# A change to a kernel

A Trainium2 kernel in raw Bass. Each change is traced through the code before it is run; then its result is given, and at the end why.

## The inputs

From the reference program:

~~~python
kernel_name = 'mk_recurrent_d2_jaxref_r8_3ac51d'
~~~

The reference program's inputs, by name, type and shape:

~~~text
L0_attn_x: float32 [8, 512, 128]
L0_attn_W: float32 [128, 384]
L0_attn_b: float32 [384]
L0_ffn_ln_g: float32 [128]
L0_ffn_ln_b: float32 [128]
L0_ffn_aw1: float32 [128, 512]
L0_ffn_ab1: float32 [512]
L0_ffn_aw2: float32 [512, 128]
L0_ffn_ab2: float32 [128]
L0_ffn_gate_w: float32 [128, 6]
L0_ffn_gate_b: float32 [6]
L0_ffn_ew1: float32 [6, 128, 256]
L0_ffn_eb1: float32 [6, 256]
L0_ffn_ew2: float32 [6, 256, 128]
L0_ffn_eb2: float32 [6, 128]
L0_ffn_gens: float32 [4, 128, 128]
L0_ffn_gc_w: float32 [256, 1]
L0_ffn_gc_b: float32 [1]
L1_attn_Mq: float32 [128, 512]
L1_attn_Mk: float32 [128, 512]
L1_attn_Mv: float32 [128, 128]
L1_ffn_Wg: float32 [128, 8]
L1_ffn_bg: float32 [8]
L1_ffn_W1: float32 [8, 128, 512]
L1_ffn_b1: float32 [8, 512]
L1_ffn_W2: float32 [8, 512, 128]
L1_ffn_b2: float32 [8, 128]
~~~

## The kernel

This version passes the check below. Parts that the changes do not touch are left out, as marked.

~~~python
from contextlib import ExitStack
import concourse.bass as bass
from concourse import mybir
F32 = mybir.dt.float32
F32R = mybir.dt.float32r
ALU = mybir.AluOpType
ACT = mybir.ActivationFunctionType
AX = mybir.AxisListType
P = 128
EPS = 1e-5
BIG = 3.0e38
TAYLOR = 12
SQUARE = 4
def recurrent_d2_kernel(nc, x, W, b, ln_g, ln_b, aw1, ab1, aw2, ab2, gate_w, gate_b, ew1, eb1, ew2, eb2,
                        gens, gc_w, gc_b, Mq, Mk, Mv, Wg, bg, W1, b1, W2, b2, out):
    B, T, D = x.shape
    TT = T // P
    NT = B * TT
    AC = aw1.shape[1] // P
    E0, H0 = ew1.shape[0], ew1.shape[2]
    EC = H0 // P
    E1, H1 = W1.shape[0], W1.shape[2]
    HC = H1 // P
    G = gens.shape[0]
    HEADS = 8
    KS = Mq.shape[1] // HEADS
    HT = T // HEADS
    VD = D // HEADS
    SC0 = float(D) ** -0.5
    SC1 = float(KS) ** -0.5
# ... lines 31 to 35 left out
    with ExitStack() as ctx:
        def sb(name, shape, dt=F32):
            return ctx.enter_context(nc.sbuf_tensor(name, shape, dt))
        early = ctx.enter_context(ExitStack())
        def sbe(name, shape, dt=F32):
            return early.enter_context(nc.sbuf_tensor(name, shape, dt))
        def sem(name):
            return ctx.enter_context(nc.semaphore(name))
        x_all = sb("x_all", [P, NT, D])
        ident = sb("ident", [P, P])
        cols = sb("cols", [P, ROWS])
        mq_d = sb("mq_d", [P, HEADS, 2, KS])
        mk_d = sb("mk_d", [P, HEADS, 2, KS])
        mv = sb("mv", [P, D])
# ... lines 50 to 52 left out
        xn_all = sb("xn_all", [P, NT, D])
        xn2T = sb("xn2T", [P, B * T])
# ... lines 55 to 65 stand in the diff
        w_qkv = sbe("w_qkv", [P, 3 * D])
        bv_bc = sbe("bv_bc", [P, D])
# ... lines 68 to 86 left out
        bn = sbe("bn", [P, NT, 6])
# ... lines 88 to 91 left out
        psum = [ctx.enter_context(nc.psum_tensor(f"bank{i}", [P, T], F32)) for i in range(8)]
        ld_x = [sem(f"ld_x{i}") for i in range(B)]
        ld_w = sem("ld_w")
        ld_late = sem("ld_late")
# ... lines 96 to 99 left out
        N_LD, N_LATE = 16 * 20, 16 * 10
# ... lines 101 to 111 left out
        def _(sp):
# ... lines 113 to 147 left out
        def _(pool):
# ... lines 149 to 156 left out
            pool.affine_select(out=ident[:, :], in_=ident[:, :], compare_op=ALU.not_equal, fill=1.0,
                               base=0, pattern=[[-1, P]], channel_multiplier=1).then_inc(cst, 1)
            pool.affine_select(out=cmask[:, :], in_=cmask[:, :], compare_op=ALU.is_ge, fill=-9.0e15,
                               base=0, pattern=[[-1, P]], channel_multiplier=1).then_inc(cst, 1)
# ... lines 161 to 175 left out
        def _(pe):
# ... lines 177 to 216 left out
        def _(dve):
# ... lines 218 to 300 left out
        def _(pool):
# ... lines 302 to 312 left out
        def _(pe):
# ... lines 314 to 371 left out
        def _(act):
# ... lines 373 to 376 left out
            with act.Fori(0, LOOPS) as i:
                for par in range(2):
# ... lines 379 to 387 left out
                    for t in range(TT):
# ... lines 389 to 391 left out
                        act.activation(pr[t % 2][:, 0:(t + 1) * P], psum[4 + t % 2][:, 0:(t + 1) * P], ACT.Exp,
                                       bias=nm0[:, t % 2:t % 2 + 1], scale=1.0,
                                       accum_out=z0[:, t % 2:t % 2 + 1]).then_inc(a_p, 1)
        @blk.vector
        def _(dve):
# ... lines 397 to 404 left out
            with dve.Fori(0, LOOPS) as i:
                for par in range(2):
# ... lines 407 to 415 left out
                    dve.tensor_scalar(xn2T[:, bass.ds(bt * T, T)], psum[1][:, :], col(ROW_G), col(ROW_LB),
                                      ALU.mult, ALU.add).then_inc(a_x2T, 1)
                    dve.wait_ge(a_qkv, bt * 3 + 3)
                    dve.tensor_tensor(va[par][:, :, :], psum[2][:, :].rearrange("p (t d) -> p t d", t=TT),
                                      bv_bc[:, :].unsqueeze(1).broadcast_to([P, TT, D]), ALU.add).then_inc(a_v, 1)
                    def top(t):
                        s = psum[4 + t % 2]
                        dve.wait_ge(a_s, bt * TT + t + 1)
                        dve.tensor_tensor(s[:, t * P:(t + 1) * P], s[:, t * P:(t + 1) * P], cmask[:, :],
                                          ALU.add).then_inc(a_dm, 1)
# ... lines 426 to 429 left out
                    def store_turned(t):
# ... lines 431 to 433 left out
                        dve.reciprocal(rz0[:, t % 2:t % 2 + 1], z0[:, t % 2:t % 2 + 1]).then_inc(a_rz, 1)
                    def store_values(t):
                        dve.wait_ge(a_rz, bt * TT + t + 3)
                        dve.wait_ge(a_o, bt * TT + t + 3)
                        dve.tensor_scalar(s_all[:, bass.ds(bt * TT + t, 1), :].rearrange("p a d -> p (a d)"),
                                          psum[VBANK[t % 2]][:, 0:P], rz0[:, t % 2:t % 2 + 1], None,
                                          ALU.mult).then_inc(a_os, 1)
# ... lines 441 to 453 left out
        def _(sp):
            sp.sem_inc(a_keep, 2)
            sp.sem_inc(a_o, 2)
# ... lines 457 to 459 left out
        hid = [sbe(f"hid{i}", [P, T]) for i in range(NU)]
        lg = sbe("lg", [P, TT, E1])
        lg0, oh1, oh2, tie, wf = (sbe(n, [P, TT, E0]) for n in ("lg0", "oh1", "oh2", "tie", "wf"))
# ... lines 463 to 468 stand in the diff
        f_dm = sem("f_dm")
        f_th = sem("f_th")
# ... lines 471 to 491 left out
        f_lg3 = sem("f_lg3")
        f_lgs3 = sem("f_lgs3")
        f_s3 = sem("f_s3")
# ... lines 495 to 497 left out
        mm3, mt3, ve3, r3 = (sbe(n, [P, TT]) for n in ("mm3", "mt3", "ve3", "r3"))
        bn3 = sbe("bn3", [P, TT, 6])
# ... lines 500 to 505 stand in the diff
                pool.wait_ge(f_xs3, bt + 1)
                pool.tensor_copy(xn_all[:, bass.ds(bt * TT, TT), :], xs3[:, :, :]).then_inc(f_k3, 1)
        @blk.tensor
        def _(pe):
            pe.wait_ge(a_os, B * TT + 2)
            pe.wait_ge(a_x2T, B + 1)
            pe.wait_ge(ld_late, N_LATE)
            def next_T(bt):
                pe.wait_ge(f_xs3, bt + 1)
                pe.wait_ge(f_ba, bt + 2)
                for t in range(TT):
                    mm = pe.transpose(psum[7][:, t * P:(t + 1) * P], xs3[:, t, :], ident[:, :])
                mm.then_inc(f_T3, 1)
            def next_scores(bt):
                pe.wait_ge(f_Ts3, bt + 1)
                pe.matmul(psum[7][0:E1, :], wg[:, :], xn2T[:, bass.ds(bt * T, T)], start=True, stop=True)\
                  .then_inc(f_lg3, 1)
            def next_turn(bt):
                pe.wait_ge(f_lgs3, bt + 1)
                for t in range(TT):
                    mm = pe.transpose(psum[7][:, t * P:(t + 1) * P], lgT3[:, t * P:(t + 1) * P], ident[:, :])
                mm.then_inc(f_lg3, 1)
            def batch_products(bt, follow):
# ... lines 529 to 534 left out
                def down(n):
                    pe.wait_ge(f_h, bt * CH + n + 1 + NU)
                    if n < AC:
                        dst, w, first, last = psum[4], w_a2[:, n, :], n == 0, n == AC - 1
                        if first:
                            pe.wait_ge(f_ab, bt + 1)
                    else:
                        e, c = (n - AC) // EC, (n - AC) % EC
                        dst, w, first, last = psum[5 + e % 2], w_e2[:, n - AC, :], c == 0, c == EC - 1
# ... lines 544 to 550 left out
                pe.wait_ge(f_s3, bt + 1)
# ... lines 552 to 584 left out
        def _(act):
# ... lines 586 to 596 left out
            def chunks(bt, follow):
                for n in range(CH):
                    act.wait_ge(f_up, bt * CH + n + 1)
                    act.wait_ge(f_dn, bt * CH + n + 1)
                    act.activation(hid[n % NU][:, :], psum[n % NU][:, :], ACT.Gelu,
                                   bias=col((ROW_AB1 if n < AC else ROW_EB1 - AC) + n), scale=1.0).then_inc(f_h, 1)
# ... lines 603 to 618 left out
        def _(dve):
# ... lines 620 to 644 left out
            def finish(bt, step):
# ... lines 646 to 654 left out
                for t in range(TT):
                    ins = dve.bn_stats(bn3[:, t, :], xt(t))
                step(ins)
                dve.memset(ve3[:, TT // 2:TT], EPS)
                for t in range(TT):
                    ins = dve.bn_aggr(mv3[:, t, :], bn3[:, t, :])
                step(ins)
                dve.tensor_tensor(ve3[:, :], ve3[:, :], mv3[:, :, 1], ALU.add).then_inc(f_v3, 1)
            def next_norm(bt):
# ... lines 664 to 667 left out
                for t in range(TT):
                    ins = dve.tensor_scalar(xs3[:, t, :], xt(t), mv3[:, t, 0:1], r3[:, t:t + 1],
# ... lines 670 to 686 left out
            def batch_steps(bt, base, follow):
# ... lines 688 to 716 left out
                def take_expert(e):
# ... lines 718 to 720 left out
                    for t in range(TT):
                        y = psum[5 + e % 2][:, t * P:(t + 1) * P]
                        if e:
                            ins = dve.scalar_tensor_tensor(acc[:, t, :], y, wf[:, t, e:e + 1], acc[:, t, :],
                                                           ALU.mult, ALU.add)
                        else:
                            ins = dve.tensor_scalar(acc[:, t, :], y, wf[:, t, 0:1], None, ALU.mult)
# ... lines 728 to 730 left out
                dve.tensor_tensor(abel[:, :, :], psum[4][:, :].rearrange("p (t d) -> p t d", t=TT),
                                  ab2_bc[:, :].unsqueeze(1).broadcast_to([P, TT, D]), ALU.add).then_inc(f_ab, 1)
# ... lines 733 to 735 left out
                dve.tensor_tensor(acc[:, :, :], acc[:, :, :], psum[7][:, :].rearrange("p (t d) -> p t d", t=TT),
                                  ALU.add).then_inc(f_ba, 1)
# ... lines 738 to 752 left out
                step(dve.tensor_tensor(tb[:, :, :], acc[:, :, :], abel[:, :, :], ALU.subtract))
                dve.tensor_reduce(gz[:, :], ta[:, :, :], AX.X, ALU.add).then_inc(f_gz, 1)
# ... lines 755 to 757 left out
            with dve.Fori(1, B) as bt:
                assert batch_steps(bt, bt * per + (first - per), True) == per
            step, _ = chain(first + (B - 1) * per)
# ... lines 761 to 766 left out
        NB = -(-(NT + E1 - 1) // 3) * 3
        BB = NB // 3
        x_sorted = nc.dram_tensor("x_sorted", [NB * P, D], F32).ap()
        y_sorted = nc.dram_tensor("y_sorted", [NB * P, D], F32).ap()
        b1_bc = sb("b1_bc", [P, E1, H1])
        b2_bc = sb("b2_bc", [P, E1, D])
        zero = sb("zero", [P, D])
        tri = sb("tri", [P, P])
# ... lines 775 to 789 stand in the diff
        t_cst = sem("t_cst")
        t_z = sem("t_z")
        t_mm = sem("t_mm")
        t_c = sem("t_c")
# ... lines 794 to 813 stand in the diff
        xg = [row(0), row(1)]
        xgT = row(2)
        ys = [row(3), row(4)]
        hs, hT = row(5, HC), row(5 + HC, HC)
        yg, th3, ob = (part(5 + 2 * HC + i * TT, TT) for i in range(3))
        slot_b = sb("slot_b", [P, TT], mybir.dt.uint32)
# ... lines 820 to 825 stand in the diff
        n_s = sem("n_s")
        n_mx = sem("n_mx")
        n_e = sem("n_e")
# ... lines 829 to 834 stand in the diff
        m_Ts = sem("m_Ts")
        m_up = sem("m_up")
        m_hs = sem("m_hs")
        m_hT = sem("m_hT")
        m_h = sem("m_h")
# ... lines 840 to 843 left out
        g_y = sem("g_y")
        g_th = sem("g_th")
# ... lines 846 to 867 stand in the diff
            turns.setdefault(AT[j] - 2, []).append((j, XT))
            turns.setdefault(AT[j], []).append((j, UP))
            turns.setdefault((AT + [TURNS - 2])[j + 1] + 1, []).append((j, DN))
            turns.setdefault(AT[j] + 2, []).append((j, HTR))
# ... lines 872 to 882 stand in the diff
            pool.wait_ge(f_dn, B * CH + NU)
            pool.wait_ge(f_s3, B + 2)
            pool.memset(zero[:, :], 0.0).then_inc(t_z, 1)
            pool.memset(ones[:, :], 1.0).then_inc(t_cst, 1)
            pool.memset(reset[:, :, :], 1.0).then_inc(t_cst, 1)
            pool.iota(thr[:, :], pattern=[[P, NT]], base=0, channel_multiplier=0,
                      allow_small_or_imprecise_dtypes=True).then_inc(t_cst, 1)
            pool.iota(blk_no[:, :], pattern=[[1, NB]], base=0, channel_multiplier=0,
                      allow_small_or_imprecise_dtypes=True).then_inc(t_cst, 1)
            pool.wait_ge(t_cst, 4)
# ... lines 893 to 902 stand in the diff
                    pool.wait_ge(n_av, bt * ST + n + 1)
                    pool.tensor_tensor(vs[n % PB][:, :], vt[:, n % TT, :, :].rearrange("p j d -> p (j d)"),
                                       rz[:, n % PB:n % PB + 1].broadcast_to([P, D]), ALU.mult).then_inc(n_vs, 1)
                    if kind == NONE:
                        if n == 0:
                            pool.wait_ge(t_slot, 1)
                            pool.wait_ge(t_z, 1 + 16)
                        pool.indirect_dma_start(
                            out=x_sorted, out_offset=bass.IndirectOffsetOnAxis(ap=slot[:, n:n + 1], axis=0),
                            in_=xn_all[:, n, :], in_offset=None).then_inc(t_sc, 16)
                    if kind == SUMS and n in (0, ST // 2):
                        k = (bt - 4) * 2 + n // (ST // 2)
                        if n == 0:
                            for par in range(2):
                                pool.wait_ge(m_st[par], 16 * 3 * uses(par)[1] + 16)
                        pool.wait_ge(g_o, k + 1)
                        pool.tensor_copy(slot_b[:, :], slot[:, bass.ds(k * TT, TT)]).then_inc(g_sl, 1)
                    if kind == SUMS and n in (1, ST // 2 + 1):
                        for t in range(TT):
                            pool.indirect_dma_start(
                                out=yg[:, t, :], out_offset=None, in_=y_sorted,
                                in_offset=bass.IndirectOffsetOnAxis(ap=slot_b[:, t:t + 1], axis=0)).then_inc(g_y, 16)
            layer1(pool, body)
        @blk.tensor
        def _(pe):
            pe.wait_ge(t_cst, 6)
# ... lines 929 to 972 stand in the diff
                        n, per = uses(j)
                        pe.wait_ge(m_ld[j % 2], 16 * (n + 1) + 16 * per * (bt - 1))
                        pe.wait_ge(m_y, k + (2 if j == 0 else 1))
                        pe.transpose(psum[6][:, 0:P], xg[j % 2][:, :], ident[:, :]).then_inc(m_T, 1)
# ... lines 977 to 990 stand in the diff
                        pe.wait_ge(m_h, k + 2)
                        if j == BB - 1:
# ... lines 993 to 995 left out
                        for c in range(HC):
                            mm = pe.matmul(psum[6][:, 0:D], hT[:, c * P:(c + 1) * P],
# ... lines 998 to 1034 stand in the diff
                        act.wait_ge(m_T, k + 1 + 1)
                        act.wait_ge(m_up, k + 1)
                        act.activation(xgT[:, :], psum[6][:, 0:P], ACT.Copy).then_inc(m_Ts, 1)
# ... lines 1038 to 1067 stand in the diff
            dve.wait_ge(f_k3, B + 1)
            dve.wait_ge(t_cst, 6)
            dve.wait_ge(f_oh3, B)
            made = [0]
            def then(ins):
                ins.then_inc(t_c, 1)
                made[0] += 1
                dve.wait_ge(t_c, made[0])
            per_e = lambda a: a.unsqueeze(2).broadcast_to([P, E1, NT])
# ... lines 1077 to 1142 stand in the diff
                        e = dve.value_load(ex[0:1, bass.ds(k, 1)], min_val=0, max_val=E1 - 1)
                        dve.wait_ge(m_up, k + 1 + 1)
                        dve.wait_ge(m_hT, k + 1)
                        dve.tensor_tensor(hs[:, :], psum[4][:, :], b1_bc[:, bass.ds(e, 1), :].rearrange("p a h -> p (a h)"),
                                          ALU.add).then_inc(m_hs, 1)
                    elif stage == DN:
                        e = dve.value_load(ex[0:1, bass.ds(k, 1)], min_val=0, max_val=E1 - 1)
                        n, per = uses(j)
                        dve.wait_ge(m_st[j % 2], 16 * (n + 1) + 16 * per * (bt - 1))
                        dve.wait_ge(m_dn, k + 1 + 1)
# ... lines 1153 to 1186 stand in the diff
            sp.sem_inc(g_st, 16)
            for par in range(2):
                sp.sem_inc(m_st[par], 16)
            for s_ in (m_T, m_up, m_hT):
                sp.sem_inc(s_, 1)
# ... lines 1192 to 1197 stand in the diff
            sp.dma_start(x_sorted.rearrange("(k p) d -> p k d", p=P), zero[:, :].unsqueeze(1).broadcast_to([P, NB, D]))\
              .then_inc(t_z, 16)
            sp.wait_ge(t_sc, 16 * NT)
# ... lines 1201 to 1203 left out
            with sp.Fori(1, 4) as bt:
                def load(j):
                    k = (bt - 1) * BB + j
                    sp.wait_ge(m_T, k + (1 if j == 0 else 0))
                    sp.dma_start(xg[j % 2][:, :], flat(xs_v[:, bass.ds(k, 1), :])).then_inc(m_ld[j % 2], 16)
                load(0)
                load(1)
                for j in range(BB):
                    k = (bt - 1) * BB + j
                    if j + 2 < BB:
                        load(j + 2)
                    sp.wait_ge(m_y, k + 1 + 2)
                    sp.dma_start(flat(ys_v[:, bass.ds(k, 1), :]), ys[j % 2][:, :]).then_inc(m_st[j % 2], 16)
            ov = out.rearrange("b (t p) d -> p (b t) d", p=P)
            with sp.Fori(0, B) as k:
                sp.wait_ge(g_o, k + 2)
                sp.dma_start(ov[:, bass.ds(k * TT, TT), :], ob[:, :, :]).then_inc(g_st, 16)
            sp.wait_ge(g_st, 16 * B + 16)
# ... lines 1222 to 1226 left out
def kernel(**inputs):
# ... lines 1228 to 1233 left out
    for name in _INS:
        a = _np.ascontiguousarray(inputs[name])
        arrays[f"in_{name}_dram"] = a
        args.append(nc.dram_tensor(f"in_{name}_dram", a.shape, _mybir.dt.from_np(a.dtype), kind="ExternalInput").ap())
    for i, (shape, dtype) in enumerate(_OUTS):
        dt = _mybir.dt.from_np(_np.dtype(dtype))
        args.append(nc.dram_tensor(f"out_{i}_dram", shape, dt, kind="ExternalOutput").ap())
# ... lines 1241 to 1244 left out
~~~

## The check

Each version is built for the chip and then run in the instruction-level simulator with its race detector on. The run must end, and the outputs must be finite and agree with the reference within bounds. A version can fail by a data race, a semaphore race, a deadlock, NaN or inf, wrong values, a read of memory that it has not written, or a refusal by the build. The simulator fills memory that was never written with NaN and refuses most reads of bytes that still belong to an earlier tile.

## Change 1, to the kernel above

~~~diff
--- before.py
+++ after.py
@@ -55,11 +55,11 @@
         oh_all = sb("oh_all", [P, NT, E1])
         w_2 = sb("w_2", [P, E1 * HC, D])
         b2_sb = sb("b2_sb", [E1, D])
-        lgT = sb("lgT", [P, T])
-        lgT3 = sb("lgT3", [P, T])
         rev = sb("rev", [P, TT, E1])
         half_neg = sb("half_neg", [P, NT])
         s_all = sbe("s_all", [P, NT, D])
+        lgT = sbe("lgT", [P, T])
+        lgT3 = sbe("lgT3", [P, T])
         cmask = sbe("cmask", [P, P])
         rows = sbe("rows", [ROWS, P])
         bqs = sbe("bqs", [P, 1])
@@ -463,6 +463,7 @@
         m1, m2, dm, th, w1t, w2t, gz, gt = (sbe(n, [P, TT]) for n in ("m1", "m2", "dm", "th", "w1t", "w2t", "gz", "gt"))
         wT = sbe("wT", [E1, T])
         acc, abel, ta, tb, tanh_r = (sbe(n, [P, TT, D]) for n in ("acc", "abel", "ta", "tb", "tanh_r"))
+        mq_ok = sem("mq_ok")
         f_lg = sem("f_lg")
         f_lgs = sem("f_lgs")
         f_c = sem("f_c")
@@ -500,6 +501,8 @@
         mv3 = sbe("mv3", [P, TT, 2])
         @blk.gpsimd
         def _(pool):
+            pool.wait_ge(ld_late, N_LATE)
+            pool.tensor_scalar(mq_d[:, :, :, :], mq_d[:, :, :, :], SC1, None, ALU.mult).then_inc(mq_ok, 1)
             with pool.Fori(0, B) as bt:
                 pool.wait_ge(f_v3, bt + 1)
                 pool.tensor_tensor(r3[:, :], ve3[:, :], half_neg[:, 0:TT], ALU.pow).then_inc(f_r3, 1)
@@ -775,15 +778,10 @@
         ones = sb("ones", [P, P])
         thr = sb("thr", [P, NT])
         blk_no = sb("blk_no", [P, NB])
-        reset = sb("reset", [P, E1, NT])
-        run = sb("run", [P, E1, NT])
-        off = sb("off", [P, E1, NT])
         cnt = sb("cnt", [P, E1])
-        gtk = sb("gtk", [P, E1, NT])
         nblk, end, beg = (sb(n, [P, E1]) for n in ("nblk", "end", "beg"))
         slot_f = sb("slot_f", [P, NT])
         slot = sb("slot", [P, NT], mybir.dt.uint32)
-        leb = sb("leb", [P, NB, E1])
         ex_f = sb("ex_f", [P, NB])
         ex = sb("ex", [P, NB], mybir.dt.int32)
         ld_b = sem("ld_b")
@@ -794,20 +792,26 @@
         t_slot = sem("t_slot")
         t_ex = sem("t_ex")
         t_sc = sem("t_sc")
-        NS = 4
+        NS = 3
         ST = HEADS * TT
-        U_V, U_QK = 0, 4
-        U_S = U_QK + 2 * HEADS
-        qh = sb("qh", [P, HEADS, T], F32R)
-        ql = sb("ql", [P, HEADS, T], F32R)
-        kk = sb("kk", [P, HEADS, HEADS, HT], F32R)
+        SH = ST // 2
+        HH = HEADS // 2
+        TH = T // 2
+        LAG = 4
+        PB = 8
+        hi = [sb(f"hi{i}", [P, 2, HH, HEADS, HT], F32R) for i in range(2)]
+        ql = [sb(f"ql{i}", [P, HH, HEADS, HT], F32R) for i in range(2)]
         vt = sb("vt", [P, TT, HEADS, VD])
-        PB = 4
+        vt_next = sb("vt_next", [P, TT, HEADS, VD])
+        oT = sb("oT", [P, T])
         pb = [sb(f"pb{i}", [P, T]) for i in range(PB)]
+        view = lambda i, a, n: pb[i][:, a * n * E1:(a + 1) * n * E1]
+        run, off = (view(PB - 1, a, NT).rearrange("p (e t) -> p e t", e=E1) for a in range(2))
+        gtk, reset = (view(PB - 2, a, NT).rearrange("p (e t) -> p e t", e=E1) for a in range(2))
+        leb = view(PB - 3, 0, NB).rearrange("p (k e) -> p k e", e=E1)
         vs = [sb(f"vs{i}", [P, D]) for i in range(PB)]
         nmx, zz, rz = (sb(n, [P, PB]) for n in ("nmx", "zz", "rz"))
         xd = sb("xd", [P, HEADS, 2, HT])
-        x1T = xd[:, :, 0, :]
         s1 = sb("s1", [P, NT, D])
         part = lambda a, n: xn_all[:, a:a + n, :]
         row = lambda a, n=1: part(a, n).rearrange("p a d -> p (a d)")
@@ -820,6 +824,7 @@
         n_xd = sem("n_xd")
         n_V = sem("n_V")
         n_Vs = sem("n_Vs")
+        n_vt = sem("n_vt")
         n_qk = sem("n_qk")
         n_hi = sem("n_hi")
         n_lo = sem("n_lo")
@@ -829,6 +834,8 @@
         n_rz = sem("n_rz")
         n_vs = sem("n_vs")
         n_av = sem("n_av")
+        n_oT = sem("n_oT")
+        n_T = sem("n_T")
         n_s1 = sem("n_s1")
         m_ld = [sem(f"m_ld{i}") for i in range(2)]
         m_T = sem("m_T")
@@ -846,22 +853,35 @@
         g_c = sem("g_c")
         g_o = sem("g_o")
         g_st = sem("g_st")
-        def ring_free(eng, bt, use):
-            u = use - NS
-            if u < U_V:
-                eng.wait_ge(n_e, bt * ST + NS)
-            elif u < U_V + 2:
-                eng.wait_ge(n_Vs, bt * 2 + u - U_V + 1)
-            elif u < U_QK:
-                eng.wait_ge(n_e, bt * ST + NS)
-            elif u < U_S:
-                eng.wait_ge(n_lo, bt * 2 * HEADS + u - U_QK + 1)
+        PAIR, HEADS_T, V_NEXT = range(3)
+        SIDE = [[(0, PAIR), (2, PAIR), (4, PAIR), (5, HEADS_T), (6, PAIR), (8, PAIR), (10, PAIR), (12, PAIR),
+                 (13, PAIR)],
+                [(0, PAIR), (2, PAIR), (4, PAIR), (5, HEADS_T), (6, PAIR), (8, PAIR), (9, V_NEXT), (10, PAIR),
+                 (11, V_NEXT), (12, PAIR), (13, PAIR)]]
+        SIDE_USES = []
+        side = {}
+        for hb in range(2):
+            for i, what in SIDE[hb]:
+                num = sum(1 for w, _ in SIDE_USES if w == what)
+                side[hb * SH + i] = (what, num, len(SIDE_USES))
+                SIDE_USES.append((what, num))
+        side_bank = lambda place: psum[(3, 5)[place % 2]]
+        PAIRS = 2 * HEADS
+        def side_free(eng, bt, place, last):
+            q = place - 2
+            what, num = SIDE_USES[q]
+            if last and q >= 0 and what != HEADS_T and (num >= HEADS or what == V_NEXT):
+                eng.wait_ge(n_lo, PAIRS * B)
+            elif what == PAIR:
+                eng.wait_ge(n_lo, bt * PAIRS + HEADS + num + 1 - (PAIRS if q < 0 else 0))
+            elif what == V_NEXT:
+                eng.wait_ge(n_Vs, bt * 2 + 2 + num + 1)
             else:
-                eng.wait_ge(n_e, bt * ST + u - U_S + 1 + NS)
+                eng.wait_ge(n_s1, bt * 2 + num + 1)
         NONE, BLOCKS, SUMS = range(3)
-        SUM_AT = ST // 2 - 2
-        TURNS = 2 * (ST + 2)
-        AT = [2 + j * (TURNS - 9) // (BB - 1) for j in range(BB)]
+        SUM_AT = (SH - 2, ST - 2)
+        TURNS = 2 * ST
+        AT = [2 + j * (TURNS - 7) // (BB - 1) for j in range(BB)]
         XT, UP, HTR, DN = range(4)
         turns = {}
         for j in range(BB):
@@ -872,11 +892,15 @@
         def uses(j):
             return j // 2, (BB + 1) // 2 if j % 2 == 0 else BB // 2
         def layer1(eng, body):
-            body(0, NONE)
+            body(0, NONE, False)
+            eng.wait_ge(t_ex, 1)
             with eng.Fori(1, 4) as bt:
-                body(bt, BLOCKS)
-            with eng.Fori(4, B) as bt:
-                body(bt, SUMS)
+                body(bt, BLOCKS, False)
+            with eng.Fori(4, B - 1) as bt:
+                body(bt, SUMS, False)
+            body(B - 1, SUMS, True)
+        def half_tokens(bt, p):
+            return bass.ds(bt * T + TH * (1 + p // HEADS), TH)
         @blk.gpsimd
         def _(pool):
             pool.wait_ge(f_x1, B)
@@ -893,10 +917,13 @@
             pool.memset(reset[:, :, 0:1], 0.0).then_inc(t_cst, 1)
             pool.affine_select(out=tri[:, :], in_=ones[:, :], compare_op=ALU.is_gt, fill=0.0, base=0,
                                pattern=[[1, P]], channel_multiplier=-1).then_inc(t_cst, 1)
-            def body(bt, kind):
+            def body(bt, kind, last):
                 for n in range(ST):
                     if n == 0:
                         pool.wait_ge(n_Vs, bt * 2 + 2)
+                        pool.wait_ge(n_vs, bt * ST + PB)
+                        pool.tensor_copy(vt[:, :, :, :], vt_next[:, :, :, :]).then_inc(n_vt, 1)
+                        pool.wait_ge(n_vt, bt + 1)
                     if kind == SUMS and n in (1, ST // 2 + 1):
                         pool.wait_ge(g_sl, (bt - 4) * 2 + n // (ST // 2) + 1)
                     pool.wait_ge(n_rz, bt * ST + n + 1)
@@ -929,44 +956,69 @@
             pe.wait_ge(f_s3, B + 2)
             pe.wait_ge(f_oh3, B)
             for i, w in enumerate((tri, ones)):
-                mm = pe.matmul(psum[4 + i][:, 0:E1 * NT], w[:, :], oh_all[:, :, :].rearrange("p t e -> p e t"),
+                mm = pe.matmul(psum[4][:, i * E1 * NT:(i + 1) * E1 * NT], w[:, :], oh_all[:, :, :].rearrange("p t e -> p e t"),
                                start=True, stop=True)
             mm.then_inc(t_mm, 1)
-            def body(bt, kind):
-                pe.wait_ge(n_xd, bt + 1)
-                for j in range(HEADS):
-                    if j % 4 == 0:
-                        ring_free(pe, bt, U_V + j // 4)
-                    mm = pe.matmul(psum[(U_V + j // 4) % NS][:, j % 4 * P:(j % 4 + 1) * P],
-                                   xd[:, j, :, :].rearrange("p a k -> p (a k)"), mv[:, :], start=True, stop=True)
-                    if j % 4 == 3:
-                        mm.then_inc(n_V, 1)
-                for u in range(2 * HEADS):
-                    w = (mq_d, mk_d)[u % 2]
-                    ring_free(pe, bt, U_QK + u)
-                    pe.matmul(psum[(U_QK + u) % NS][:, :], w[:, u // 2, :, :].rearrange("p a k -> p (a k)"), x1T,
-                              start=True, stop=True).then_inc(n_qk, 1)
+            def pair(bank, g, tokens):
+                for i, w in enumerate((mq_d, mk_d)):
+                    mm = pe.matmul(bank[:, i * TH:(i + 1) * TH], w[:, g, :, :].rearrange("p a k -> p (a k)"),
+                                   xn2T[:, tokens], start=True, stop=True)
+                mm.then_inc(n_qk, 1)
+            def v_part(bank, v):
+                for j in range(HH):
+                    mm = pe.matmul(bank[:, j * P:(j + 1) * P], xd[:, v * HH + j, :, :].rearrange("p a k -> p (a k)"),
+                                   mv[:, :], start=True, stop=True)
+                mm.then_inc(n_V, 1)
+            def turn_heads(bank, t):
+                pe.wait_ge(n_oT, t + 1)
+                for h in range(HH):
+                    mm = pe.transpose(bank[:, h * P:(h + 1) * P], oT[:, h * P:(h + 1) * P], ident[:, :])
+                mm.then_inc(n_T, 1)
+            def value(bt, n):
+                h, m = n % ST // TT, n % TT
+                pe.wait_ge(n_vs, bt * ST + n + 1 + PB)
+                if n % SH == 0:
+                    pe.wait_ge(n_oT, bt * 2 + n // SH + 1)
+                for c in range(TT):
+                    mm = pe.matmul(psum[7][c * 2 * VD:(c + 1) * 2 * VD, h % HH * P:(h % HH + 1) * P],
+                                   vs[n % PB][:, c * 2 * VD:(c + 1) * 2 * VD], pb[n % PB][:, c * P:(c + 1) * P],
+                                   start=(n % SH == 0), stop=(m == TT - 1), skip_group_check=True)
+                mm.then_inc(n_av, 1)
+            pe.wait_ge(n_xd, 1)
+            pe.wait_ge(mq_ok, 1)
+            for v in range(2):
+                v_part(side_bank(v), v)
+            for g in range(HEADS):
+                if g < 2:
+                    pe.wait_ge(n_Vs, g + 1)
+                else:
+                    pe.wait_ge(n_lo, g - 1)
+                pair(side_bank(g), g, bass.ds(0, TH))
+            def body(bt, kind, last):
                 def score(n):
                     h, m = n // TT, n % TT
-                    if n == 0:
-                        pe.wait_ge(n_lo, (bt + 1) * 2 * HEADS)
-                    ring_free(pe, bt, U_S + n)
-                    keys = kk[:, h, 2 * m:2 * m + 2, :].rearrange("p a k -> p (a k)")
-                    for i, q in enumerate((qh, ql)):
-                        mm = pe.matmul(psum[(U_S + n) % NS][:, :], keys, q[:, :, h * HT:(h + 1) * HT],
+                    if n % SH == 0:
+                        pe.wait_ge(n_lo, bt * PAIRS + HEADS * (n // SH + 1))
+                    before = n - NS if n >= NS else max(range(n, ST, NS)) - ST
+                    pe.wait_ge(n_e, bt * ST + before + 1 + NS)
+                    par, h = h // HH, h % HH
+                    keys = hi[par][:, 1, h, 2 * m:2 * m + 2, :].rearrange("p a k -> p (a k)")
+                    for i, q in enumerate((hi[par][:, 0, h, :, :], ql[par][:, h, :, :])):
+                        mm = pe.matmul(psum[n % NS][:, :], keys, q.rearrange("p g k -> p (g k)"),
                                        start=(i == 0), stop=(i == 1))
                     mm.then_inc(n_s, 1)
-                def value(n):
-                    h, m = n // TT, n % TT
-                    pe.wait_ge(n_vs, bt * ST + n + 1 + PB)
-                    if n % (4 * TT) == 0:
-                        pe.wait_ge(n_s1, bt * (HEADS // 4) + h // 4 + 1)
-                    for c in range(TT):
-                        o = h % 4 * P + c * 2 * VD
-                        mm = pe.matmul(psum[7][:, o:o + 2 * VD], pb[n % PB][:, c * P:(c + 1) * P],
-                                       vs[n % PB][:, c * 2 * VD:(c + 1) * 2 * VD],
-                                       start=(n % (4 * TT) == 0 and c == 0), stop=(m == TT - 1), skip_group_check=True)
-                    mm.then_inc(n_av, 1)
+                def beside(n):
+                    what, num, place = side[n]
+                    if what == PAIR and not (last and num >= HEADS):
+                        side_free(pe, bt, place, last)
+                        pair(side_bank(place), num % HEADS, half_tokens(bt, num))
+                    elif what == V_NEXT and not last:
+                        side_free(pe, bt, place, last)
+                        pe.wait_ge(n_xd, bt + 2)
+                        v_part(side_bank(place), num)
+                    elif what == HEADS_T and not (kind == NONE and num == 0):
+                        side_free(pe, bt, place, last)
+                        turn_heads(side_bank(place), bt * 2 + num)
                 def block(j, stage):
                     k = (bt - 1) * BB + j
                     if stage == XT:
@@ -977,14 +1029,13 @@
                     elif stage == UP:
                         e = pe.value_load(ex[0:1, bass.ds(k, 1)], min_val=0, max_val=E1 - 1)
                         pe.wait_ge(m_Ts, k + 1)
-                        pe.wait_ge(m_hs, k + 1)
+                        pe.wait_ge(m_h, k + 1)
                         pe.matmul(psum[4][:, :], xgT[:, :], w_1[:, bass.ds(e, 1), :].rearrange("p a h -> p (a h)"),
                                   start=True, stop=True).then_inc(m_up, 1)
                     elif stage == HTR:
                         pe.wait_ge(m_hs, k + 2)
-                        pe.wait_ge(m_h, k + 1)
                         for c in range(HC):
-                            mm = pe.transpose(psum[5][:, c * P:(c + 1) * P], hs[:, c * P:(c + 1) * P], ident[:, :])
+                            mm = pe.transpose(psum[4][:, c * P:(c + 1) * P], hs[:, c * P:(c + 1) * P], ident[:, :])
                         mm.then_inc(m_hT, 1)
                     else:
                         e = pe.value_load(ex[0:1, bass.ds(k, 1)], min_val=0, max_val=E1 - 1)
@@ -998,37 +1049,48 @@
                                            w_2[:, bass.ds(e * HC + c, 1), :].rearrange("p a d -> p (a d)"),
                                            start=(c == 0), stop=(c == HC - 1))
                         mm.then_inc(m_dn, 1)
-                for n in range(ST + 2):
-                    if n < ST:
-                        score(n)
+                for n in range(ST):
+                    score(n)
+                    if n in side:
+                        beside(n)
                     for half in range(2):
                         for j, stage in turns.get(2 * n + half, []) if kind == BLOCKS else []:
                             block(j, stage)
-                        if n >= 2 and half == 0:
-                            value(n - 2)
-            pe.wait_ge(t_ex, 1)
+                        if half == 0 and not (kind == NONE and n < LAG):
+                            value(bt, n - LAG)
             layer1(pe, body)
+            for n in range(-LAG, 0):
+                value(B, n)
+            pe.wait_ge(n_s1, B * 2)
+            pe.wait_ge(n_lo, B * PAIRS)
+            turn_heads(side_bank(0), B * 2)
         @blk.scalar
         def _(act):
             act.sem_inc(n_e, NS)
+            act.sem_inc(n_oT, 1)
             act.sem_inc(m_y, 2)
             act.sem_inc(m_h, 1)
             act.sem_inc(m_dn, 1)
             act.wait_ge(f_x1, B)
             act.wait_ge(f_dn, B * CH + NU)
             act.wait_ge(f_s3, B + 2)
-            def body(bt, kind):
+            def tokens_twice(bt):
+                act.wait_ge(n_V, bt * 2)
                 act.activation(xd[:, :, :, :], xn2T[:, bass.ds(bt * T, T)].rearrange("p (j k) -> p j k", j=HEADS)
                                .unsqueeze(2).broadcast_to([P, HEADS, 2, HT]), ACT.Copy).then_inc(n_xd, 1)
-                for u in range(2 * HEADS):
-                    act.wait_ge(n_qk, bt * 2 * HEADS + u + 1)
-                    bank = psum[(U_QK + u) % NS]
-                    if u % 2 == 0:
-                        ins = act.activation(qh[:, u // 2, :], bank[:, :], ACT.Copy, scale=SC1)
-                    else:
-                        ins = act.activation(kk[:, :, u // 2, :], bank[:, :].rearrange("p (h k) -> p h k", h=HEADS),
-                                             ACT.Copy)
-                    ins.then_inc(n_hi, 1)
+            def round_pair(bank, par, g, done):
+                act.wait_ge(n_qk, done + 1)
+                act.activation(hi[par][:, :, :, g, :], bank[:, :].rearrange("p (s h k) -> p s h k", s=2, h=HH),
+                               ACT.Copy).then_inc(n_hi, 1)
+            def take_values(t):
+                act.wait_ge(n_av, t * SH + PB)
+                act.wait_ge(n_T, t)
+                act.activation(oT[:, :], psum[7][:, :], ACT.Copy).then_inc(n_oT, 1)
+            act.activation(xd[:, :, :, :], xn2T[:, 0:T].rearrange("p (j k) -> p j k", j=HEADS)
+                           .unsqueeze(2).broadcast_to([P, HEADS, 2, HT]), ACT.Copy).then_inc(n_xd, 1)
+            for g in range(HEADS):
+                round_pair(side_bank(g), 0, g, g)
+            def body(bt, kind, last):
                 def block(j, stage):
                     k = (bt - 1) * BB + j
                     if stage == XT:
@@ -1038,30 +1100,36 @@
                     elif stage == HTR:
                         act.wait_ge(m_hT, k + 1 + 1)
                         act.wait_ge(m_dn, k + 1)
-                        act.activation(hT[:, :], psum[5][:, :], ACT.Relu).then_inc(m_h, 1)
+                        act.activation(hT[:, :], psum[4][:, :], ACT.Relu).then_inc(m_h, 1)
                 def tanh_y(k):
                     act.wait_ge(g_y, (k + 1) * 16 * TT)
                     act.wait_ge(g_o, k + 1)
                     act.activation(th3[:, :, :], yg[:, :, :], ACT.Tanh, scale=0.5).then_inc(g_th, 1)
-                for n in range(ST + 2):
-                    if n < ST:
-                        act.wait_ge(n_mx, bt * ST + n + 1)
-                        act.wait_ge(n_av, bt * ST + n + 1)
-                        act.activation(pb[n % PB][:, :], psum[(U_S + n) % NS][:, :], ACT.Exp,
-                                       bias=nmx[:, n % PB:n % PB + 1], scale=1.0,
-                                       accum_out=zz[:, n % PB:n % PB + 1]).then_inc(n_e, 1)
+                for n in range(ST):
+                    act.wait_ge(n_mx, bt * ST + n + 1)
+                    act.wait_ge(n_av, bt * ST + n + 1)
+                    act.activation(pb[n % PB][:, :], psum[n % NS][:, :], ACT.Exp,
+                                   bias=nmx[:, n % PB:n % PB + 1], scale=1.0,
+                                   accum_out=zz[:, n % PB:n % PB + 1]).then_inc(n_e, 1)
+                    what, num, place = side.get(n, (None, 0, 0))
+                    if what == PAIR and not (last and num >= HEADS):
+                        round_pair(side_bank(place), (1 + num // HEADS) % 2, num % HEADS, bt * PAIRS + HEADS + num)
+                    if n % SH == LAG - 1 and not (kind == NONE and n < SH):
+                        take_values(bt * 2 + n // SH)
+                    if n == SH // 2 and not last:
+                        tokens_twice(bt + 1)
                     for half in range(2):
                         for j, stage in turns.get(2 * n + half, []) if kind == BLOCKS else []:
                             block(j, stage)
-                    if kind == SUMS and n == SUM_AT:
-                        tanh_y((bt - 4) * 2)
-                if kind == SUMS:
-                    tanh_y((bt - 4) * 2 + 1)
+                    if kind == SUMS and n in SUM_AT:
+                        tanh_y((bt - 4) * 2 + n // SH)
             layer1(act, body)
+            take_values(B * 2)
         @blk.vector
         def _(dve):
             dve.sem_inc(n_av, PB)
             dve.sem_inc(n_s1, 1)
+            dve.sem_inc(n_T, 1)
             dve.sem_inc(m_hs, 1)
             dve.sem_inc(g_o, 1)
             dve.wait_ge(f_dn, B * CH + NU)
@@ -1077,66 +1145,83 @@
             et = lambda a: a[:, :, :].rearrange("p e t -> p (e t)")
             dve.wait_ge(t_mm, 1)
             pre = psum[4][:, 0:E1 * NT]
-            tot = psum[5][:, 0:E1 * NT]
-            then(dve.tensor_tensor_scan(et(run), et(reset), tot, 0.0, ALU.mult, ALU.add))
-            then(dve.tensor_tensor(et(off), et(run), tot, ALU.subtract))
-            then(dve.tensor_tensor(et(off), et(off), pre, ALU.add))
-            then(dve.tensor_copy(cnt[:, :], run[:, :, NT - 1]))
-            then(dve.tensor_tensor(gtk[:, :, :], per_e(cnt[:, :]), thr[:, :].unsqueeze(1).broadcast_to([P, E1, NT]),
-                                   ALU.is_gt))
-            then(dve.tensor_reduce(nblk[:, :], gtk[:, :, :], AX.X, ALU.add))
-            then(dve.tensor_tensor_scan(end[:, :], ones[:, 0:E1], nblk[:, :], 0.0, ALU.mult, ALU.add))
-            then(dve.tensor_tensor(beg[:, :], end[:, :], nblk[:, :], ALU.subtract))
-            then(dve.tensor_scalar(beg[:, :], beg[:, :], float(P), None, ALU.mult))
-            then(dve.tensor_tensor(off[:, :, :], off[:, :, :], per_e(beg[:, :]), ALU.add))
-            then(dve.tensor_tensor(off[:, :, :], off[:, :, :], oh_all[:, :, :].rearrange("p t e -> p e t"), ALU.mult))
-            then(dve.tensor_reduce(slot_f[:, :], off[:, :, :].rearrange("p e t -> p t e"), AX.X, ALU.add))
-            dve.tensor_copy(slot[:, :], slot_f[:, :]).then_inc(t_slot, 1)
-            then(dve.tensor_tensor(leb[:, :, :], end[:, :].unsqueeze(1).broadcast_to([P, NB, E1]),
-                                   blk_no[:, :].unsqueeze(2).broadcast_to([P, NB, E1]), ALU.is_le))
-            then(dve.tensor_reduce(ex_f[:, :], leb[:, :, :], AX.X, ALU.add))
-            then(dve.tensor_scalar(ex_f[:, :], ex_f[:, :], float(E1 - 1), None, ALU.min))
-            dve.tensor_copy(ex[:, :], ex_f[:, :]).then_inc(t_ex, 1)
-            dve.wait_ge(t_ex, 1)
+            tot = psum[4][:, E1 * NT:2 * E1 * NT]
+            def counts():
+                then(dve.tensor_tensor_scan(et(run), et(reset), tot, 0.0, ALU.mult, ALU.add))
+                then(dve.tensor_tensor(et(off), et(run), tot, ALU.subtract))
+                then(dve.tensor_tensor(et(off), et(off), pre, ALU.add))
+                then(dve.tensor_copy(cnt[:, :], run[:, :, NT - 1]))
+                then(dve.tensor_tensor(gtk[:, :, :], per_e(cnt[:, :]),
+                                       thr[:, :].unsqueeze(1).broadcast_to([P, E1, NT]), ALU.is_gt))
+            def first_blocks():
+                then(dve.tensor_reduce(nblk[:, :], gtk[:, :, :], AX.X, ALU.add))
+                then(dve.tensor_tensor_scan(end[:, :], ones[:, 0:E1], nblk[:, :], 0.0, ALU.mult, ALU.add))
+                then(dve.tensor_tensor(beg[:, :], end[:, :], nblk[:, :], ALU.subtract))
+                then(dve.tensor_scalar(beg[:, :], beg[:, :], float(P), None, ALU.mult))
+            def slots():
+                then(dve.tensor_tensor(off[:, :, :], off[:, :, :], per_e(beg[:, :]), ALU.add))
+                then(dve.tensor_tensor(off[:, :, :], off[:, :, :], oh_all[:, :, :].rearrange("p t e -> p e t"),
+                                       ALU.mult))
+                then(dve.tensor_reduce(slot_f[:, :], off[:, :, :].rearrange("p e t -> p t e"), AX.X, ALU.add))
+                dve.tensor_copy(slot[:, :], slot_f[:, :]).then_inc(t_slot, 1)
+            def block_experts():
+                then(dve.tensor_tensor(leb[:, :, :], end[:, :].unsqueeze(1).broadcast_to([P, NB, E1]),
+                                       blk_no[:, :].unsqueeze(2).broadcast_to([P, NB, E1]), ALU.is_le))
+                then(dve.tensor_reduce(ex_f[:, :], leb[:, :, :], AX.X, ALU.add))
+                then(dve.tensor_scalar(ex_f[:, :], ex_f[:, :], float(E1 - 1), None, ALU.min))
+                dve.tensor_copy(ex[:, :], ex_f[:, :]).then_inc(t_ex, 1)
+            def store_v(bank, v, done):
+                dve.wait_ge(n_V, done + 1)
+                src = bank[:, :].rearrange("p (j m r d) -> p m j r d", j=HH, m=TT, r=2)
+                for r in range(2):
+                    ins = dve.tensor_copy(vt_next[r * HT:(r + 1) * HT, :, v * HH:(v + 1) * HH, :],
+                                          src[r * HT:(r + 1) * HT, :, :, r, :])
+                ins.then_inc(n_Vs, 1)
+            def rest_of_pair(bank, par, g, done):
+                dve.wait_ge(n_hi, done + 1)
+                parts = bank[:, :].rearrange("p (s h k) -> p s h k", s=2, h=HH)
+                dve.tensor_tensor(ql[par][:, :, g, :], parts[:, 0], hi[par][:, 0, :, g, :].bitcast(F32), ALU.subtract)
+                low = hi[par][KS:P, 1, :, g, :]
+                dve.tensor_tensor(low, parts[KS:P, 1], low.bitcast(F32), ALU.subtract).then_inc(n_lo, 1)
+            def take_heads(bank, t):
+                dve.wait_ge(n_T, t + 1)
+                src = bank[:, :].rearrange("p (a b c j d) -> p b a c j d", a=2, b=2, c=TT, j=2)
+                for half in range(2):
+                    for j in range(2):
+                        ins = dve.tensor_copy(
+                            s1[half * HT:(half + 1) * HT, bass.ds(t * 2 - 2, 2), :]
+                            .rearrange("p a (c j d) -> p a c j d", c=TT, j=2)[:, :, :, j, :],
+                            src[j * HT:(j + 1) * HT, half, :, :, j, :])
+                ins.then_inc(n_s1, 1)
+            for v in range(2):
+                store_v(side_bank(v), v, v)
+            for g in range(HEADS):
+                rest_of_pair(side_bank(g), 0, g, g)
+                if g in (1, 3, 5, 7):
+                    (counts, first_blocks, slots, block_experts)[g // 2]()
             dve.wait_ge(ld_b, 32)
-            def body(bt, kind):
-                for i in range(2):
-                    dve.wait_ge(n_V, bt * 2 + i + 1)
-                    src = psum[(U_V + i) % NS][:, :].rearrange("p (j m r d) -> p m j r d", j=4, m=TT, r=2)
-                    for r in range(2):
-                        ins = dve.tensor_copy(vt[r * HT:(r + 1) * HT, :, 4 * i:4 * i + 4, :],
-                                              src[r * HT:(r + 1) * HT, :, :, r, :])
-                    ins.then_inc(n_Vs, 1)
-                for u in range(2 * HEADS):
-                    dve.wait_ge(n_hi, bt * 2 * HEADS + u + 1)
-                    bank = psum[(U_QK + u) % NS]
-                    if u % 2 == 0:
-                        ins = dve.scalar_tensor_tensor(ql[:, u // 2, :], bank[:, :], SC1, qh[:, u // 2, :].bitcast(F32),
-                                                       ALU.mult, ALU.subtract)
-                    else:
-                        low = kk[KS:P, :, u // 2, :]
-                        ins = dve.tensor_tensor(low, bank[KS:P, :].rearrange("p (h k) -> p h k", h=HEADS),
-                                                low.bitcast(F32), ALU.subtract)
-                    ins.then_inc(n_lo, 1)
+            def sum_up(k):
+                dve.wait_ge(g_th, k + 1)
+                dve.wait_ge(n_s1, k * 2 + 3)
+                dve.wait_ge(g_st, k * 16 + 16)
+                rows = bass.ds(k * TT, TT)
+                dve.scalar_tensor_tensor(ob[:, :, :], th3[:, :, :], 1.0, yg[:, :, :], ALU.add, ALU.mult)\
+                   .then_inc(g_c, 1)
+                dve.wait_ge(g_c, k * 2 + 1)
+                dve.scalar_tensor_tensor(ob[:, :, :], ob[:, :, :], 0.5, s1[:, rows, :], ALU.mult, ALU.mult)\
+                   .then_inc(g_c, 1)
+                dve.wait_ge(g_c, k * 2 + 2)
+                dve.tensor_tensor(ob[:, :, :], ob[:, :, :], x_all[:, rows, :], ALU.add).then_inc(g_o, 1)
+            def body(bt, kind, last):
                 def maxima(n):
                     dve.wait_ge(n_s, bt * ST + n + 1)
                     dve.wait_ge(n_e, bt * ST + n + 1)
-                    dve.tensor_reduce(nmx[:, n % PB:n % PB + 1], psum[(U_S + n) % NS][:, :], AX.X, ALU.max,
+                    dve.tensor_reduce(nmx[:, n % PB:n % PB + 1], psum[n % NS][:, :], AX.X, ALU.max,
                                       negate=True).then_inc(n_mx, 1)
                 def inverse(n):
                     dve.wait_ge(n_e, bt * ST + n + 1 + NS)
                     dve.wait_ge(n_vs, bt * ST + n + 1)
                     dve.reciprocal(rz[:, n % PB:n % PB + 1], zz[:, n % PB:n % PB + 1]).then_inc(n_rz, 1)
-                def take_heads(g):
-                    dve.wait_ge(n_av, bt * ST + (g + 1) * 4 * TT + PB)
-                    src = psum[7][:, :].rearrange("p (a b c j d) -> p b a c j d", a=2, b=2, c=TT, j=2)
-                    for half in range(2):
-                        for j in range(2):
-                            ins = dve.tensor_copy(
-                                s1[half * HT:(half + 1) * HT, bass.ds(bt * TT + 2 * g, 2), :]
-                                .rearrange("p a (c j d) -> p a c j d", c=TT, j=2)[:, :, :, j, :],
-                                src[j * HT:(j + 1) * HT, half, :, :, j, :])
-                    ins.then_inc(n_s1, 1)
                 def block(j, stage):
                     k = (bt - 1) * BB + j
                     if stage == UP:
@@ -1153,34 +1238,31 @@
                         dve.tensor_tensor(ys[j % 2][:, :], psum[6][:, 0:D],
                                           b2_bc[:, bass.ds(e, 1), :].rearrange("p a d -> p (a d)"), ALU.add)\
                            .then_inc(m_y, 1)
-                def sum_up(k, base):
-                    dve.wait_ge(g_th, k + 1)
-                    dve.wait_ge(n_s1, k * 2 + 3)
-                    dve.wait_ge(g_st, k * 16 + 16)
-                    rows = bass.ds(k * TT, TT)
-                    dve.scalar_tensor_tensor(ob[:, :, :], th3[:, :, :], 1.0, yg[:, :, :], ALU.add, ALU.mult)\
-                       .then_inc(g_c, 1)
-                    dve.wait_ge(g_c, base + 1)
-                    dve.scalar_tensor_tensor(ob[:, :, :], ob[:, :, :], 0.5, s1[:, rows, :], ALU.mult, ALU.mult)\
-                       .then_inc(g_c, 1)
-                    dve.wait_ge(g_c, base + 2)
-                    dve.tensor_tensor(ob[:, :, :], ob[:, :, :], x_all[:, rows, :], ALU.add).then_inc(g_o, 1)
-                for n in range(ST + 2):
-                    if n < ST:
-                        maxima(n)
-                    if 1 <= n <= ST:
+                for n in range(ST):
+                    maxima(n)
+                    if n or not kind == NONE:
                         inverse(n - 1)
+                    what, num, place = side.get(n - 1, (None, 0, 0))
+                    if what == PAIR and not (last and num >= HEADS):
+                        rest_of_pair(side_bank(place), (1 + num // HEADS) % 2, num % HEADS, bt * PAIRS + HEADS + num)
+                    what, num, place = side.get(n, (None, 0, 0))
+                    if what == V_NEXT and not last:
+                        if num == 0:
+                            dve.wait_ge(n_vt, bt + 1)
+                        store_v(side_bank(place), num, bt * 2 + 2 + num)
+                    elif what == HEADS_T and not (kind == NONE and num == 0):
+                        take_heads(side_bank(place), bt * 2 + num)
                     for half in range(2):
                         for j, stage in turns.get(2 * n + half, []) if kind == BLOCKS else []:
                             block(j, stage)
-                    if n == 4 * TT + 1:
-                        take_heads(0)
-                    if kind == SUMS and n == SUM_AT:
-                        sum_up((bt - 4) * 2, (bt - 4) * 4)
-                take_heads(1)
-                if kind == SUMS:
-                    sum_up((bt - 4) * 2 + 1, (bt - 4) * 4 + 2)
+                    if kind == SUMS and n in SUM_AT and not (last and n > SH):
+                        sum_up((bt - 4) * 2 + n // SH)
             layer1(dve, body)
+            dve.wait_ge(n_e, B * ST + NS)
+            dve.wait_ge(n_vs, B * ST)
+            dve.reciprocal(rz[:, PB - 1:PB], zz[:, PB - 1:PB]).then_inc(n_rz, 1)
+            take_heads(side_bank(0), B * 2)
+            sum_up(B - 1)
         @blk.sync
         def _(sp):
             sp.sem_inc(n_vs, PB)
@@ -1192,6 +1274,7 @@
             sp.wait_ge(f_x1, B)
             sp.wait_ge(f_dn, B * CH + NU)
             sp.wait_ge(f_k3, B + 1)
+            sp.wait_ge(f_s3, B + 2)
             sp.dma_start(b1_bc[:, :, :], b1.rearrange("e h -> (e h)").partition_broadcast(P)).then_inc(ld_b, 16)
             sp.dma_start(b2_bc[:, :, :], b2.rearrange("e d -> (e d)").partition_broadcast(P)).then_inc(ld_b, 16)
             sp.wait_ge(t_z, 1)
~~~

### Trace

1. The diff in order.
 - `lgT`, `lgT3` move from `sb` to `sbe`.
 - `mq_ok` is added, and Pool scales `mq_d` by SC1 in place.
 - `reset/run/off/gtk/leb` become views of `pb[5..7]`. NS goes 4→3 and PB 4→8. `hi`, `vt_next`, `oT` are added, and `ql` is split in two.
 - New semaphores: `n_vt`, `n_oT`, `n_T`.
 - A `SIDE` schedule runs over banks 3 and 5, replacing `ring_free`. AT, TURNS and SUM_AT change.
 - Pool copies `vt_next` to `vt`.
 - PE gets pairs, V parts, transposed values and `turn_heads`. UP and HTR both use bank 4.
 - ACT and DVE are rebuilt to match, with a tail after the last batch. SP gains a wait on `f_s3`.

2. Sizes. A PSUM bank is [128, T] fp32, so T=512, TT=4, HT=64, ST=32, SH=16. D=128, KS=64 and B=8 follow from the layouts and from `sum_up` covering k=0..7. NB=3·BB; 2·E1·NT columns must fit 512, which E1=8, NT=32 does exactly, giving NB=39 and BB=13. `leb` takes 312 of 512 columns. `hi` plus `ql` is 48 KiB, as `qh/ql/kk` was. Net growth is about 5 KiB, but the total includes unprinted tensors and cannot be formed.

3. `lgT3` becomes early storage; can `b1_bc` or `b2_bc` land on it too soon? `b1_bc` (16 KiB) covers `s_all`, and `b2_bc` can cover the two moved tensors. The added `sp.wait_ge(f_s3, B + 2)` is the wait that Pool, PE and ACT already use for that phase. The increments of `f_s3` are left out; the printed consumers agree.

4. `mq_d`: Pool waits `ld_late`, writes, and increments `mq_ok`; PE waits `mq_ok` before its first pair. SC1=1/8 is a power of two, so scaling the weight loses nothing. The remainder is now `bank - hi`, consistent with an unscaled Copy.

5. Views in `pb`: can an Exp overwrite `run` or `leb` during `counts`? Exp(5..7) of batch 0 waits `n_mx`. DVE issues `maxima(0)` only after `block_experts`, each intermediate step being closed by `then`. Pool's `reset` memset precedes through `t_cst`. Which early tensors lie below `pb` and `xd` cannot be placed; Pool and ACT keep their phase waits.

6. Side banks, prologue: V parts use banks 3 and 5; pairs g=0,1 wait `n_Vs` 1,2; g≥2 waits `n_lo` g-1. There are 20 places, an even number, so bank parity is the same in every batch. Place 0, bt=0: q=-2 is PAIR 14, wait 8+14+1-16=7, so pair 6 of bank 3 is done. Place 1 waits 8. At bt=1 place 0 waits 23 = 8+15, right.

7. HEADS_T 0 is skipped in batch 0; is bank 5 then protected at place 5? Its wait `n_s1>=1` is met by the seed alone. Place 4, earlier on PE, waited `n_lo>=11`, which covers pair 1, the last user of bank 5. That closes it.

8. V_NEXT: place 15 (n=25) waits pair 11; place 17 waits `n_Vs` bt·2+3; place 19 waits bt·2+4. The prologue supplies 2, so these match. `vt_next` is overwritten only after `n_vt` bt+1. Pool's copy waits `n_vs` bt·32+8, all earlier `vs` writes. `xd` is rewritten after `n_V` (bt+1)·2.

9. `hi[1]` for nums 0–7 and `hi[0]` for nums 8–15: pair 0 of a batch is issued after score 31 of the previous one, pair 8 after score 16. ACT writes after `n_qk`. The Trainium skill's TensorE page states that MATMULs complete in program order, so the old keys have been read. Score 0 waits bt·16+8 and score 16 waits bt·16+16, exactly the needed pairs.

10. Score banks, three: n=0 gives before=-2 (bank 0 last held n=30), n=1 gives -1, n=2 gives -3. With seed 3 the waits are bt·32+2, +3, +1. n=3 waits 4, so Exp 0 is finished. All agree.

11. Values: with PB=8 seeded in `n_av`, Exp(n) and Pool(n) wait for value n-8. PE runs value n-4 in loop n; it needs inverse(n-4), in DVE loop n-3, whose `maxima(n-3)` uses an issued score. Negative n reaches the previous batch: -4%8=4=28%8.

12. Does `start` destroy sums in bank 7? At n%16=0 four matmuls use `start`, c=0..3 writing partitions 32c..32c+31, one quadrant each. The skill's PSUM page says `first_mm` clears the bank only in quadrants written. Later heads use fresh columns, whose bits are clear, and overwrite on first touch. K=128, so there are no different row tiles.

13. Head exchange: `take_values(1)` at n=19 waits `n_av>=24` (16 values) and `n_T>=1`, which only the seed can give, as `turn_heads(1)` waits `n_oT>=2`. Value 16, in loop n=20, waits `n_oT>=2`. `turn_heads(t)` raises `n_T` to t+1. The double transpose restores [token, h·128+c·32+d]; `t*2-2` equals the old `bt*TT+2*g`.

14. Bank 4: UP waits `m_h` k+1 (relu k-1 done); HTR waits `m_hs` k+2 (UP evacuated). The dropped `m_h` wait in HTR is covered by UP. AT runs from 2 to 59; last HTR is turn 61, last DN turn 63, within 64. `pre` and `tot` are read before `t_ex`, which PE waits before blocks.

15. Sums: k=6 at bt=7, n=14 needs `n_s1` 15, given by t=14 at n=5. k=7 is left to the tail. `tanh_y(7)` at n=30 needs `g_o` 8 = 1+7.

16. Tail: `n_lo` totals 8+7·16+8=128=`B*PAIRS`; place 12 of the last batch waits that too. `take_values(16)` waits 264=256+8 and `n_T` 16; `turn_heads(16)` waits `n_oT` 17 and `n_s1` 16. DVE's last reciprocal frees Pool's n=31. No cycle appears.

17. Operands: each DVE op with a PSUM input takes only one; Pool touches SBUF only; the `hi` write has three free dims. The riskiest new access is the `hi`/side-bank reuse, closed by the `n_qk` wait in `round_pair` and the `n_lo`, `n_Vs` and `n_s1` waits in `side_free`, with the `n_lo` wait in `score` for the new values. What remains open is unprinted: the SBUF total and the early overlap. The forecast is a pass.

Verdict before the run: it passes the check (chance of passing: 72 in 100).

### Result

The version passed the check.

## Why change 1 passed

A near version failed with a data race:

~~~text
RaceCondition: Single-core race (core 0)
WRITE(lgT3) without proper synchronization with prior op WRITE(b2_bc) that updates ld_b to 32, but this WRITE only waited on ld_b >= 0. The prior op is SDMA packets on HWDGE queue of SP (qSPDynamicHW) engines 0,1,2,3,4,5,6,7,8,9,10,11,12,13,14,15 (#39 on engine 0).
Prior Instruction I-8692 :  SP DMACopy out=[dt.float32@b2_bc_set:[[1024, 128], [1, 1024]]] in=[dt.float32@in_L1_ffn_b2_dram_set:[[0, 128], [1, 1024]]] queue=qSPDynamicHW mode=Copy oob_is_err=True cce_op=AluOpType.bypass single_packet=False ant_dge_precooked=True  update:S[ld_b]+=16
[cut]
~~~

From that version to this one:

~~~diff
--- before.py
+++ after.py
@@ -871,5 +871,5 @@
             q = place - 2
             what, num = SIDE_USES[q]
-            if last and num >= HEADS or last and what == V_NEXT:
+            if last and q >= 0 and what != HEADS_T and (num >= HEADS or what == V_NEXT):
                 eng.wait_ge(n_lo, PAIRS * B)
             elif what == PAIR:
@@ -1275,4 +1275,5 @@
             sp.wait_ge(f_dn, B * CH + NU)
             sp.wait_ge(f_k3, B + 1)
+            sp.wait_ge(f_s3, B + 2)
             sp.dma_start(b1_bc[:, :, :], b1.rearrange("e h -> (e h)").partition_broadcast(P)).then_inc(ld_b, 16)
             sp.dma_start(b2_bc[:, :, :], b2.rearrange("e d -> (e d)").partition_broadcast(P)).then_inc(ld_b, 16)
~~~

Moving `lgT` and `lgT3` from `sb` to `sbe` puts them in the early storage that later tensors reuse, and that is where the change could most easily have broken. `b2_bc` is allocated afterwards with `sb`, and SP fills it by DMA while the router code may still be running. In the layer-0 part PE reads `lgT3` in `next_turn`, and another engine writes it before that.

SP's older waits, `f_x1`, `f_dn` and `f_k3`, do not cover that use. `f_k3` counts Pool's copy of `xs3` to `xn_all`, which is on a different branch from the scores and their turn. The added `sp.wait_ge(f_s3, B + 2)` is what holds the two DMAs back until that branch is through; Pool, PE and ACT already wait for the same count.

The near version lacks this line. It also differs in `side_free`: there places 0 and 1 of the last batch wait for `n_lo` 128, while only 120 can be reached before PE's later pairs. That is a separate fault, which the message does not report. Its message names the pair: the DMA into `b2_bc` that brings `ld_b` to 32, and a write of `lgT3` with no ordering between them. The rule comes from the message: an SP DMA's write and another engine's write to the same bytes need a semaphore path. The increments of `f_s3` are not printed, so their placement rests on the passing run. Before the change `lgT3` was in `sb` storage, which `b2_bc` could not reuse.

On a chip. No chip run of this version is shown, and a pass in the simulator leaves that open.

The trace in hindsight. The forecast was right. Step 3 decided it: it asked whether `b1_bc` or `b2_bc` lands on the moved tensors and named the added `f_s3` wait, which the near version's race confirms. Its placement of `b1_bc` over `s_all` was not shown by any printed line, and the increments of `f_s3` are left out. Step 2's doubt about the SBUF total and step 5's about early tensors under `pb` and `xd` are settled for the simulator by the pass. Recounted against the code, the waits in steps 6 to 16 hold, among them 7 and 8 for places 0 and 1, 128 for `n_lo` and 264 for `n_av`.

To carry over. When a tensor moves into storage that later tensors reuse, check that every later writer of those bytes, a DMA on another queue included, waits for the moved tensor's last use and not only for a neighbouring branch.
